# A change to a kernel

A Trainium2 kernel in raw Bass. Each change is traced through the code before it is run; then its result is given, and at the end why.

## The inputs

From the reference program:

~~~python
kernel_name = 'mk_dlrm_tower_d1_rec_r8_147a77'
~~~

The reference program's inputs, by name, type and shape:

~~~text
dense_ctx: float32 [512, 16]
ids: int32 [512, 16]
tbl_0: float32 [1250, 256]
tbl_1: float32 [1250, 256]
tbl_2: float32 [12500, 256]
tbl_3: float32 [1000, 256]
tbl_4: float32 [12500, 256]
tbl_5: float32 [1250, 256]
tbl_6: float32 [12500, 256]
tbl_7: float32 [1000, 256]
tbl_8: float32 [1250, 256]
tbl_9: float32 [1250, 256]
tbl_10: float32 [1250, 256]
tbl_11: float32 [12500, 256]
tbl_12: float32 [12500, 256]
tbl_13: float32 [1250, 256]
tbl_14: float32 [12500, 256]
tbl_15: float32 [12500, 256]
W_top1: float32 [64, 512]
b_top1: float32 [512]
W_top2: float32 [512, 256]
b_top2: float32 [256]
W_top3: float32 [256, 1]
L0_rec_Ws: float32 [3, 16, 256]
L0_rec_bs: float32 [3, 16]
~~~

## The kernel

This version passes the check below. Lines that stand in the diff are not repeated here, as marked.

~~~python
from contextlib import ExitStack
import numpy as np
import concourse.bass as bass
from concourse import mybir
F32 = mybir.dt.float32
I32 = mybir.dt.int32
ACT = mybir.ActivationFunctionType
ALU = mybir.AluOpType
AX = mybir.AxisListType
B, F, E = 512, 16, 256
P = 128
GB = P // F
NT = 4
TR = P // NT
# ... lines 15 to 34 stand in the diff
    with ctx:
        def sb(name, shape, dt=F32):
            return ctx.enter_context(nc.sbuf_tensor(name, shape, dt))
        def pb(name, shape):
            return ctx.enter_context(nc.psum_tensor(name, shape, F32))
        def sem(name):
            return ctx.enter_context(nc.semaphore(name))
        ids_sb = sb("ids_sb", [P, B // GB], I32)
        vocab_sb = sb("vocab_sb", [P, 3])
# ... lines 44 to 85 stand in the diff
        dense_in = sem("dense_in")
# ... lines 87 to 93 stand in the diff
        dve_products = sem("dve_products")
        pool_products = sem("pool_products")
        yd_ready = sem("yd_ready")
        yd_read = sem("yd_read")
        y_ready = sem("y_ready")
        y_summed = sem("y_summed")
        z_diag_ready = sem("z_diag_ready")
        z0_ready = sem("z0_ready")
        zx_ready = sem("zx_ready")
# ... lines 103 to 130 stand in the diff
            sp.dma_start(ids_sb[:], ids).then_inc(ids_in, 16)
            sp.dma_start(vocab_sb[:], vocab).then_inc(ids_in, 16)
            for tile, src in ((ident_sb, ident), (w0_sb, w0), (w1a_sb, w1a), (w2a_sb, w2a),
                              (bias_sb, bias), (mask_g_sb, mask_g), (mask_j_sb, mask_j),
                              (spread_sb[0], spread0), (spread_sb[1], spread1)):
                sp.dma_start(tile[:], src).then_inc(consts_in, 16)
            for tile, src in ((sel_sb, sel), (w1_sb, w1), (b1_sb, b1), (w2_sb, w2), (b2_sb, b2),
                              (w3_sb, w3)):
# ... lines 139 to 242 stand in the diff
            def link(ins):
                chain[0] += 1
                ins.then_inc(dve_step, 1)
                dve.wait_ge(dve_step, chain[0])
            dve.wait_ge(ids_in, 32)
            link(dve.tensor_scalar(idneg[:], ids_sb[:], 0.0, vocab_sb[:, 0:1], ALU.is_lt, ALU.mult))
            link(dve.tensor_tensor(idf[:], ids_sb[:], idneg[:], ALU.add))
            link(dve.tensor_scalar(idneg[:], idf[:], 0.0, vocab_sb[:, 1:2], ALU.max, ALU.min))
# ... lines 251 to 361 stand in the diff
                for r in range(2):
                    for c in range(EC):
# ... lines 364 to 422 stand in the diff
    p = np.arange(P)
    first = np.concatenate([[0], np.cumsum(VOCAB)[:-1]])
    vocab = np.stack([np.tile(v, GB) for v in (np.array(VOCAB), np.array(VOCAB) - 1, first)],
                     axis=1).astype(f32)
    def halves(low, high):
        w = np.zeros((EC, P, TR), f32)
        for at, l in ((0, low), (F, high)):
            if l is not None:
                w[:, :, at:at + F] = a["L0_rec_Ws"][l].T.reshape(EC, P, F)
        return w.transpose(1, 0, 2)
    row, tile = p % TR, p // TR
    same = tile[:, None] == tile[None, :]
    low = row < F
    sel = np.zeros((P, 3, 80), f32)
    for l, rows in ((0, low), (1, low), (2, ~low)):
        sel[p[rows], l, 32 * l + row[rows] % F] = 1
    bs = a["L0_rec_bs"]
    w1 = np.zeros((P, H1), f32)
    for l in range(4):
        w1[32 * l:32 * l + F] = a["W_top1"][F * l:F * l + F]
    return {
        "table": np.concatenate([a[f"tbl_{f}"] for f in range(F)], axis=0),
        "ids": a["ids"].reshape(B // GB, P).T, "vocab": vocab,
        "ident": np.eye(P, dtype=f32),
        "mask_g": (row[:, None] % F == np.arange(F)).astype(f32),
        "mask_j": (tile[:, None] == np.arange(NT)).astype(f32),
        "spread0": (same & low[:, None] & low[None, :]).astype(f32),
        "spread1": (same & low[:, None] & ~low[None, :]).astype(f32),
        "sel": sel,
        "w0": halves(0, 0), "w1a": halves(1, None), "w2a": halves(None, 2),
        "bias": np.stack([np.tile(np.concatenate([bs[0], bs[0]]), NT),
                          np.tile(np.concatenate([bs[1], bs[2]]), NT)], axis=1),
        "w1": w1, "b1": a["b_top1"].reshape(H1 // P, P).T,
        "w2": a["W_top2"].reshape(H1 // P, P, H2).transpose(1, 0, 2),
        "b2": a["b_top2"].reshape(H2 // P, P).T,
        "w3": a["W_top3"].reshape(H2 // P, P).T,
        "dense": a["dense_ctx"].T,
    }
def kernel(**inputs):
    import concourse.bacc as bacc
    from concourse.bass_utils import run_bass_kernel_spmd
    nc = bacc.Bacc("TRN2", target_bir_lowering=False, num_devices=1)
    arrays, args = {}, {}
    for name, v in layout(inputs).items():
        v = np.ascontiguousarray(v)
        arrays[f"in_{name}"] = v
        args[name] = nc.dram_tensor(f"in_{name}", v.shape, mybir.dt.from_np(v.dtype),
                                    kind="ExternalInput").ap()
    out = nc.dram_tensor("out_0", (1, B), F32, kind="ExternalOutput").ap()
    build(nc, out=out, **args)
    r = run_bass_kernel_spmd(nc, [arrays], core_ids=[0])
    return r.results[0]["out_0"].reshape(B, 1)
~~~

## The check

Each version is built for the chip and then run in the instruction-level simulator with its race detector on. The run must end, and the outputs must be finite and agree with the reference within bounds. A version can fail by a data race, a semaphore race, a deadlock, NaN or inf, wrong values, a read of memory that it has not written, or a refusal by the build. The simulator fills memory that was never written with NaN and refuses most reads of bytes that still belong to an earlier tile.

## Change 1, to the kernel above

~~~diff
--- before.py
+++ after.py
@@ -15,20 +15,23 @@
 UB = NT * GB
 UC = UB * F
 NU = B // UB
-NB = NU // 2
-BT = 2 * GB
+NV = 4
 EC = E // P
 PAIRS = F * (F - 1) // 2
 QB = GB // 2
 YC = QB * PAIRS
-NS = NB + 1
+NS = NU + 1
 H1, H2 = 512, 256
+HC1, HC2 = H1 // P, H2 // P
 VOCAB = [1250, 1250, 12500, 1000, 12500, 1250, 12500, 1000, 1250, 1250, 1250, 12500, 12500, 1250,
          12500, 12500]
 FIRST_PAIR = [0] + [sum(F - k for k in range(1, d)) for d in range(1, F)]
-POOL_D = [1, 2]
+POOL_D = [1, 2, 9]
 DVE_D = [d for d in range(1, F) if d not in POOL_D]
-MID = 6
+CUT1, CUT2 = 2, 6
+ROWS = 80
+MLP = [(0, 8), (8, 4), (12, 4)]
+PER_MLP = 1 + HC1 + HC2 + 1
 def build(nc, table, ids, vocab, ident, mask_g, mask_j, spread0, spread1, sel, w0, w1a, w2a, bias,
           w1, b1, w2, b2, w3, dense, out):
     ctx = ExitStack()
@@ -44,42 +47,44 @@
         idf = sb("idf", [P, B // GB])
         idneg = sb("idneg", [P, B // GB])
         idx = sb("idx", [P, B // GB], I32)
-        X = [sb(f"X{p}", [P, 2 * NT, E]) for p in range(2)]
-        XT = [sb(f"XT{p}", [P, 2, EC, UC]) for p in range(2)]
+        X = sb("X", [P, NV, NT, E])
+        XT = sb("XT", [P, NV, EC, UC])
         XX = sb("XX", [P, 2, EC, UC])
         PR = sb("PR", [P, 2, EC, UB, PAIRS])
-        U = sb("U", [P, NS, BT, F])
-        relu_d = sb("relu_d", [P, NB, BT, F])
-        z_off = sb("z_off", [P, NB * BT])
-        z_diag = sb("z_diag", [P, BT])
-        z0 = sb("z0", [P, NB * BT])
-        zl = sb("zl", [P, NS + 1, BT])
-        zx = [sb(f"zx{k}", [P, BT, F]) for k in range(2)]
-        prod = sb("prod", [P, BT, F, F])
+        U = sb("U", [P, NS, GB, F])
+        relu_d = sb("relu_d", [P, NU, GB, F])
+        z_off = sb("z_off", [P, NU * GB])
+        z_diag = sb("z_diag", [P, GB])
+        z0 = sb("z0", [P, NU * GB])
+        zl = sb("zl", [P, NS + 1, GB])
+        zx = [sb(f"zx{k}", [P, GB, F]) for k in range(2)]
+        prod = sb("prod", [P, GB, F, F])
+        zeros = sb("zeros", [P, F * F])
         ident_sb = sb("ident_sb", [P, P])
         mask_g_sb = sb("mask_g_sb", [P, F])
         mask_j_sb = sb("mask_j_sb", [P, NT])
         spread_sb = [sb(f"spread{k}_sb", [P, P]) for k in range(2)]
-        sel_sb = sb("sel_sb", [P, 3, 80])
+        sel_sb = sb("sel_sb", [P, 3, ROWS])
         w0_sb = sb("w0_sb", [P, EC, TR])
         w1a_sb = sb("w1a_sb", [P, EC, TR])
         w2a_sb = sb("w2a_sb", [P, EC, TR])
         bias_sb = sb("bias_sb", [P, 2])
         bias2 = sb("bias2", [P, 1])
         w1_sb = sb("w1_sb", [P, H1])
-        b1_sb = sb("b1_sb", [P, H1 // P])
-        w2_sb = sb("w2_sb", [P, H1 // P, H2])
-        b2_sb = sb("b2_sb", [P, H2 // P])
-        w3_sb = sb("w3_sb", [P, H2 // P])
+        b1_sb = sb("b1_sb", [P, HC1])
+        w2_sb = sb("w2_sb", [P, HC1, H2])
+        b2_sb = sb("b2_sb", [P, HC2])
+        w3_sb = sb("w3_sb", [P, HC2])
         zj = sb("zj", [P, 3, B])
         H = sb("H", [P, B])
-        h1 = sb("h1", [P, H1 // P, B])
-        h2 = sb("h2", [P, H2 // P, B])
+        h1 = sb("h1", [P, HC1, B])
+        h2 = sb("h2", [P, HC2, B])
         y_sb = sb("y_sb", [1, B])
         T = pb("T", [P, EC, UC])
         Y = pb("Y", [P, 4, 512])
         YD = pb("YD", [P, 512])
-        ZB = pb("ZB", [P, BT, F * 2])
+        ZB = pb("ZB", [P, 512])
+        zb = ZB[:, 0:GB * F].rearrange("q (b g) -> q b g", b=GB)
         ids_in = sem("ids_in")
         consts_in = sem("consts_in")
         weights_in = sem("weights_in")
@@ -87,7 +92,7 @@
         index_ready = sem("index_ready")
         dve_step = sem("dve_step")
         bias2_ready = sem("bias2_ready")
-        gathered = [sem("gathered_even"), sem("gathered_odd")]
+        gathered = [sem(f"gathered{v}") for v in range(NV)]
         transposed = sem("transposed")
         xt_ready = sem("xt_ready")
         xx_ready = sem("xx_ready")
@@ -103,28 +108,37 @@
         zb_ready = sem("zb_ready")
         prod_ready = sem("prod_ready")
         stage_summed = sem("stage_summed")
+        tail_prod = sem("tail_prod")
+        tail_act = sem("tail_act")
+        tail_dve = sem("tail_dve")
         zj_ready = sem("zj_ready")
         h_cleared = sem("h_cleared")
-        h_psum = sem("h_psum")
-        h_ready = sem("h_ready")
-        h1_ready = sem("h1_ready")
-        h1_relu = sem("h1_relu")
-        h2_ready = sem("h2_ready")
-        h2_relu = sem("h2_relu")
-        out_ready = sem("out_ready")
-        y_copied = sem("y_copied")
+        mlp_psum = sem("mlp_psum")
+        mlp_sbuf = sem("mlp_sbuf")
         stored = sem("stored")
         def wait(eng, s, value):
             if not isinstance(value, int) or value > 0:
                 eng.wait_ge(s, value)
-        def slots(engine, body):
-            for p in range(2):
-                body(0, p, False, False)
-            with engine.Fori(1, NB // 2 - 1) as i:
-                for p in range(2):
-                    body(i, p, True, False)
-            for p in range(2):
-                body(NB // 2 - 1, p, True, p == 1)
+        def steps(engine, body):
+            for v in range(NV):
+                body(0, v)
+            with engine.Fori(1, NU // NV - 1) as i:
+                for v in range(NV):
+                    body(i, v)
+            for v in range(NV):
+                body(NU // NV - 1, v)
+        def mlp_psum_tiles(k, phase):
+            w = MLP[k][1] * UB
+            if k == len(MLP) - 1:
+                return ([ZB[0:ROWS, 0:w]], [Y[:, c, 0:w] for c in range(HC1)],
+                        [T[:, c, 0:w] for c in range(HC2)], [YD[0:1, 0:w]])[phase]
+            flat = T[:].rearrange("q c n -> q (c n)")
+            rows = (ROWS, P, P, 1)[phase]
+            return [flat[0:rows, c * w:(c + 1) * w] for c in range((1, HC1, HC2, 1)[phase])]
+        def before(n, limit):
+            return not isinstance(n, int) or n < limit
+        def after(n, limit):
+            return not isinstance(n, int) or n >= limit
         block = ctx.enter_context(nc.Block())
         @block.sync
         def _(sp):
@@ -139,104 +153,117 @@
                 sp.dma_start(tile[:], src).then_inc(weights_in, 16)
             sp.wait_ge(h_cleared, 1)
             sp.dma_start(H[96:96 + F, :], dense).then_inc(dense_in, 16)
-            sp.wait_ge(y_copied, 1)
+            sp.wait_ge(mlp_sbuf, PER_MLP * len(MLP))
             sp.dma_start(out, y_sb[:]).then_inc(stored, 16)
             sp.wait_ge(stored, 16)
-        def multiply(eng, p, u, d):
+        def multiply(eng, v, d):
             n = F - d
-            x = XT[p][:, u, :, :].rearrange("q c (b f) -> q (c b) f", f=F)
-            o = PR[:, u, :, :, :].rearrange("q c b s -> q (c b) s")
+            x = XT[:, v, :, :].rearrange("q c (b f) -> q (c b) f", f=F)
+            o = PR[:, v % 2, :, :, :].rearrange("q c b s -> q (c b) s")
             return eng.tensor_tensor(o[:, :, FIRST_PAIR[d]:FIRST_PAIR[d] + n], x[:, :, 0:n],
                                      x[:, :, d:F], ALU.mult)
         @block.gpsimd
         def _(pool):
             pool.wait_ge(index_ready, 1)
-            def gather(t):
-                wait(pool, transposed, 2 * (t - 1))
-                wait(pool, gathered[t % 2], 16 * 2 * NT * (t // 2))
-                for g in range(2 * NT):
+            def gather(n):
+                wait(pool, transposed, n - NV + 1)
+                wait(pool, gathered[n % NV], 16 * NT * (n // NV))
+                for g in range(NT):
                     pool.indirect_dma_start(
-                        out=X[t % 2][:, g, :], out_offset=None, in_=table,
+                        out=X[:, n % NV, g, :], out_offset=None, in_=table,
                         in_offset=bass.IndirectOffsetOnAxis(
-                            ap=idx[:, 2 * NT * t + g:2 * NT * t + g + 1], axis=0),
-                    ).then_inc(gathered[t % 2], 16)
+                            ap=idx[:, NT * n + g:NT * n + g + 1], axis=0),
+                    ).then_inc(gathered[n % NV], 16)
             gather(0)
             gather(1)
-            for t in range(NB):
-                for u in range(2):
-                    n = 2 * t + u
-                    pool.wait_ge(xt_ready, n + 1)
-                    wait(pool, y_ready, n - 1)
-                    for d in POOL_D:
-                        last = multiply(pool, t % 2, u, d)
-                    last.then_inc(pool_products, 1)
-                if t + 2 < NB:
-                    gather(t + 2)
+            for n in range(NU):
+                pool.wait_ge(xt_ready, n + 1)
+                wait(pool, y_ready, 2 * (n - 1))
+                for d in POOL_D:
+                    last = multiply(pool, n % NV, d)
+                last.then_inc(pool_products, 1)
+                if n + 2 < NU:
+                    gather(n + 2)
         @block.scalar
         def _(act):
-            def fill(i, p, u):
-                n = 4 * i + 2 * p + u
+            def fill(n, v):
                 act.wait_ge(transposed, n + 1)
-                if u == 0:
-                    wait(act, dve_products, n - 2)
-                    wait(act, pool_products, n - 2)
-                    wait(act, yd_ready, n)
-                act.activation(XT[p][:, u, :, :], T[:], ACT.Copy).then_inc(xt_ready, 1)
+                wait(act, dve_products, n - NV + 1)
+                wait(act, pool_products, n - NV + 1)
+                wait(act, yd_ready, n - NV + 2)
+                act.activation(XT[:, v, :, :], T[:], ACT.Copy).then_inc(xt_ready, 1)
                 wait(act, yd_ready, n - 1)
-                act.activation(XX[:, u, :, :], T[:], ACT.Square).then_inc(xx_ready, 1)
-            def read_yd(n, t, u):
+                act.activation(XX[:, v % 2, :, :], T[:], ACT.Square).then_inc(xx_ready, 1)
+            def read_yd(n):
                 act.wait_ge(yd_ready, n + 1)
-                act.activation(relu_d[:, bass.ds(t, 1), u * GB:(u + 1) * GB, :], YD[:, 0:P],
-                               ACT.Relu, bias=bias_sb[:, 0:1]).then_inc(yd_read, 1)
-                act.activation(U[:, bass.ds(t, 1), u * GB:(u + 1) * GB, :], YD[:, P:2 * P],
-                               ACT.Copy).then_inc(yd_read, 1)
-            def sum_y(n, u):
-                act.wait_ge(y_ready, n + 1)
+                act.activation(relu_d[:, bass.ds(n, 1), :, :], YD[:, 0:P], ACT.Relu,
+                               bias=bias_sb[:, 0:1]).then_inc(yd_read, 1)
+                act.activation(U[:, bass.ds(n, 1), :, :], YD[:, P:2 * P], ACT.Copy)\
+                    .then_inc(yd_read, 1)
+            def sum_y(n, parity):
                 for r in range(2):
+                    act.wait_ge(y_ready, 2 * n + r + 1)
                     for b in range(QB):
-                        y = Y[:, 2 * u + r, b * PAIRS:(b + 1) * PAIRS]
+                        y = Y[:, 2 * parity + r, b * PAIRS:(b + 1) * PAIRS]
                         last = act.activation(y, y, ACT.Relu, bias=bias2[:], scale=2.0,
                                               accum_out=z_off[:, bass.ds(n * GB + r * QB + b, 1)])
                 last.then_inc(y_summed, 1)
-            def sum_stage(s):
-                act.wait_ge(prod_ready, s + 1)
-                for b in range(BT):
+            def sum_prod(s, samples):
+                for b in samples:
                     q = prod[:, b, :, :]
                     last = act.activation(q, q, ACT.Relu, bias=bias_sb[:, 1:2],
                                           accum_out=zl[:, bass.ds(s + 1, 1), b:b + 1])
-                last.then_inc(stage_summed, 1)
-            fill(0, 0, 0)
+                return last
+            def mlp(k, phase, psum, whole):
+                u0, nu = MLP[k]
+                cols = slice(u0 * UB, (u0 + nu) * UB)
+                first, size = ((0, 1), (1, HC1), (1 + HC1, HC2), (1 + HC1 + HC2, 1))[phase]
+                for c in range(size):
+                    done = PER_MLP * k + first + (size if whole else c + 1)
+                    act.wait_ge(mlp_psum, done)
+                    if phase == 0:
+                        ins = act.activation(H[0:ROWS, cols], psum[c], ACT.Copy)
+                    elif phase == 1:
+                        ins = act.activation(h1[:, c, cols], psum[c], ACT.Relu,
+                                             bias=b1_sb[:, c:c + 1])
+                    elif phase == 2:
+                        ins = act.activation(h2[:, c, cols], psum[c], ACT.Relu,
+                                             bias=b2_sb[:, c:c + 1])
+                    else:
+                        ins = act.activation(y_sb[:, cols], psum[c], ACT.Copy)
+                    ins.then_inc(mlp_sbuf, 1)
+            fill(0, 0)
             act.wait_ge(consts_in, 16 * 9)
             act.wait_ge(bias2_ready, 1)
-            def slot(i, p, staged, last):
-                t = 2 * i + p
-                fill(i, p, 1)
-                read_yd(2 * t, t, 0)
-                if staged or p:
-                    sum_y(2 * t - 1, 1)
-                if not last:
-                    fill(i + p, 1 - p, 0)
-                read_yd(2 * t + 1, t, 1)
-                if staged:
-                    sum_stage(t - 2)
-                sum_y(2 * t, 0)
-            slots(nc.scalar, slot)
+            def step(i, v):
+                n = NV * i + v
+                if before(n, NU - 1):
+                    fill(n + 1, (v + 1) % NV)
+                if after(n, 1):
+                    read_yd(n - 1)
+                    sum_y(n - 1, (v - 1) % 2)
+                if isinstance(n, int) and n >= NU - NV:
+                    if n == NU - NV:
+                        act.wait_ge(weights_in, 16 * 6)
+                    mlp(0, n - (NU - NV), mlp_psum_tiles(0, n - (NU - NV)), True)
+                if after(n, 2):
+                    act.wait_ge(prod_ready, n - 1)
+                    sum_prod(n - 2, range(GB)).then_inc(stage_summed, 1)
+            steps(nc.scalar, step)
+            read_yd(NU - 1)
             sum_y(NU - 1, 1)
             act.wait_ge(yd_ready, NU + 1)
-            act.activation(U[:, NB, :, :], YD[:, 0:2 * P], ACT.Copy).then_inc(yd_read, 1)
-            for s in range(NS - 3, NS):
-                sum_stage(s)
-            act.wait_ge(weights_in, 16 * 6)
-            for c in range(H1 // P):
-                act.wait_ge(h1_ready, c + 1)
-                act.activation(h1[:, c, :], Y[:, c, :], ACT.Relu, bias=b1_sb[:, c:c + 1])\
-                    .then_inc(h1_relu, 1)
-            for c in range(H2 // P):
-                act.wait_ge(h2_ready, c + 1)
-                act.activation(h2[:, c, :], T[:, c, :], ACT.Relu, bias=b2_sb[:, c:c + 1])\
-                    .then_inc(h2_relu, 1)
-            act.wait_ge(out_ready, 1)
-            act.activation(y_sb[:], YD[0:1, :], ACT.Copy).then_inc(y_copied, 1)
+            act.activation(U[:, NU, :, :], YD[:, P:2 * P], ACT.Copy).then_inc(yd_read, 1)
+            for phase in range(2):
+                mlp(1, phase, mlp_psum_tiles(1, phase), True)
+            act.wait_ge(tail_prod, 1)
+            sum_prod(NS - 2, range(QB)).then_inc(tail_act, 1)
+            for phase in range(2, 4):
+                mlp(1, phase, mlp_psum_tiles(1, phase), True)
+            act.wait_ge(tail_prod, 2)
+            sum_prod(NS - 1, range(QB)).then_inc(tail_act, 1)
+            for phase in range(4):
+                mlp(2, phase, mlp_psum_tiles(2, phase), False)
         @block.vector
         def _(dve):
             chain = [0]
@@ -251,111 +278,131 @@
             dve.tensor_scalar(idx[:], idneg[:], vocab_sb[:, 2:3], None, ALU.add)\
                 .then_inc(index_ready, 1)
             dve.memset(H[:], 0.0).then_inc(h_cleared, 1)
+            link(dve.memset(zeros[:], 0.0))
             link(dve.memset(zl[:, 0, :], 0.0))
             dve.wait_ge(consts_in, 16 * 9)
             dve.tensor_scalar(bias2[:], bias_sb[:, 0:1], 2.0, None, ALU.mult)\
                 .then_inc(bias2_ready, 1)
+            def spread(dst, src):
+                dve.tensor_tensor(dst[:], src.broadcast_to([P, GB, F]),
+                                  mask_g_sb[:].rearrange("q (x g) -> q x g", x=1)
+                                  .broadcast_to([P, GB, F]), ALU.mult).then_inc(zx_ready, 1)
             def spread_z0(s):
-                dve.wait_ge(y_summed, 2 * s + 2)
-                dve.wait_ge(yd_read, 4 * s + 4)
+                dve.wait_ge(yd_read, 2 * s + 2)
                 dve.tensor_reduce(z_diag[:], relu_d[:, bass.ds(s, 1), :, :], axis=AX.X, op=ALU.add)\
                     .then_inc(z_diag_ready, 1)
+                dve.wait_ge(y_summed, s + 1)
                 dve.wait_ge(z_diag_ready, s + 1)
-                dve.tensor_tensor(z0[:, bass.ds(s * BT, BT)], z_off[:, bass.ds(s * BT, BT)],
+                dve.tensor_tensor(z0[:, bass.ds(s * GB, GB)], z_off[:, bass.ds(s * GB, GB)],
                                   z_diag[:], ALU.add).then_inc(z0_ready, 1)
+                wait(dve, zb_ready, s)
                 dve.wait_ge(z0_ready, s + 1)
-                wait(dve, zb_ready, s)
-                spread(zx[0], z0[:, bass.ds(s * BT, BT)].rearrange("q (b x) -> q b x", x=1))
+                spread(zx[0], z0[:, bass.ds(s * GB, GB)].rearrange("q (b x) -> q b x", x=1))
             def spread_zl(s):
-                wait(dve, stage_summed, s)
                 spread(zx[1], zl[:, bass.ds(s, 1), :].rearrange("q x b -> q b x"))
-            def spread(dst, src):
-                dve.tensor_tensor(dst[:], src.broadcast_to([P, BT, F]),
-                                  mask_g_sb[:].rearrange("q (x g) -> q x g", x=1)
-                                  .broadcast_to([P, BT, F]), ALU.mult).then_inc(zx_ready, 1)
-            def outer(s):
+            def outer(s, b0, b1):
+                nb = b1 - b0
+                return dve.tensor_tensor(
+                    prod[:, b0:b1, :, :],
+                    U[:, bass.ds(s, 1), b0:b1, :].rearrange("q x b f -> q b f x")
+                    .broadcast_to([P, nb, F, F]),
+                    zb[:, b0:b1, :].rearrange("q b (x g) -> q b x g", x=1)
+                    .broadcast_to([P, nb, F, F]), ALU.mult)
+            def sum_prod(s, samples):
+                for b in samples:
+                    q = prod[:, b, :, :].rearrange("q f g -> q (f g)")
+                    last = dve.scalar_tensor_tensor(
+                        out=q, in0=q, scalar=bias_sb[:, 1:2], in1=zeros[:], op0=ALU.add,
+                        op1=ALU.max, accum_out=zl[:, s + 1, b:b + 1])
+                last.then_inc(tail_dve, 1)
+            def spread_all(k, l):
+                u0, nu = MLP[k]
+                src = z0[:, u0 * GB:(u0 + nu) * GB] if l == 0 else \
+                    zl[:, u0 + l:u0 + l + nu, :].rearrange("q s b -> q (s b)")
+                dve.tensor_tensor(
+                    zj[:, l, u0 * UB:(u0 + nu) * UB].rearrange("q (n j b) -> q n j b", n=nu, j=NT),
+                    src.rearrange("q (n x b) -> q n x b", n=nu, x=1).broadcast_to([P, nu, NT, GB]),
+                    mask_j_sb[:].rearrange("q (x j y) -> q x j y", x=1, y=1)
+                    .broadcast_to([P, nu, NT, GB]), ALU.mult).then_inc(zj_ready, 1)
+            def products(v, distances):
+                for d in distances:
+                    last = multiply(dve, v, d)
+                return last
+            def step(i, v):
+                n = NV * i + v
+                dve.wait_ge(xt_ready, n + 1)
+                wait(dve, y_ready, 2 * (n - 1))
+                products(v, DVE_D[:CUT1])
+                if after(n, 2):
+                    spread_z0(n - 2)
+                    wait(dve, stage_summed, n - 2)
+                    spread_zl(n - 2)
+                products(v, DVE_D[CUT1:CUT2])
+                if after(n, 2):
+                    dve.wait_ge(zb_ready, n - 1)
+                    outer(n - 2, 0, GB).then_inc(prod_ready, 1)
+                products(v, DVE_D[CUT2:]).then_inc(dve_products, 1)
+                if isinstance(n, int) and n == NU - NV:
+                    for l in range(3):
+                        spread_all(0, l)
+            steps(nc.vector, step)
+            spread_z0(NU - 2)
+            dve.wait_ge(stage_summed, NU - 2)
+            spread_zl(NU - 2)
+            for l in range(3):
+                spread_all(1, l)
+            dve.wait_ge(zb_ready, NU - 1)
+            outer(NU - 2, 0, GB).then_inc(prod_ready, 1)
+            dve.wait_ge(prod_ready, NU - 1)
+            sum_prod(NU - 2, range(GB))
+            for s in range(NU - 1, NS):
+                dve.wait_ge(tail_dve, s - NU + 2)
+                wait(dve, tail_act, s - NU + 1)
+                spread_zl(s)
+                if s < NU:
+                    spread_z0(s)
+                else:
+                    dve.wait_ge(yd_read, 2 * NU + 1)
                 dve.wait_ge(zb_ready, s + 1)
-                wait(dve, stage_summed, s)
-                dve.tensor_tensor(
-                    prod[:],
-                    U[:, bass.ds(s, 1), :, :].rearrange("q x b f -> q b f x")
-                    .broadcast_to([P, BT, F, F]),
-                    ZB[:, :, 0:F].rearrange("q b (x g) -> q b x g", x=1)
-                    .broadcast_to([P, BT, F, F]), ALU.mult).then_inc(prod_ready, 1)
-            def products(n, p, u, distances):
-                for d in distances:
-                    last = multiply(dve, p, u, d)
-                return last
-            def spread_all(l):
-                if l == 0:
-                    dve.wait_ge(z0_ready, NB)
-                    src = z0[:]
-                else:
-                    dve.wait_ge(stage_summed, NB - 1 + l)
-                    src = zl[:, l:l + NB, :].rearrange("q s b -> q (s b)")
-                dve.tensor_tensor(
-                    zj[:, l, :].rearrange("q (n j b) -> q n j b", n=NU, j=NT),
-                    src.rearrange("q (n x b) -> q n x b", n=NU, x=1).broadcast_to([P, NU, NT, GB]),
-                    mask_j_sb[:].rearrange("q (x j y) -> q x j y", x=1, y=1)
-                    .broadcast_to([P, NU, NT, GB]), ALU.mult).then_inc(zj_ready, 1)
-            def slot(i, p, staged, last):
-                t = 2 * i + p
-                for u in range(2):
-                    n = 2 * t + u
-                    dve.wait_ge(xt_ready, n + 1)
-                    wait(dve, y_ready, n - 1)
-                    products(n, p, u, DVE_D[:MID])
-                    if staged and u == 0:
-                        spread_z0(t - 2)
-                        spread_zl(t - 2)
-                    products(n, p, u, DVE_D[MID:]).then_inc(dve_products, 1)
-                    if staged and u == 0:
-                        outer(t - 2)
-            slots(nc.vector, slot)
-            for s in range(NS - 3, NS):
-                if s < NB:
-                    spread_z0(s)
-                if s == NB - 1:
-                    spread_all(0)
-                spread_zl(s)
-                if s == NB:
-                    dve.wait_ge(yd_read, 2 * NU + 1)
-                outer(s)
-            spread_all(1)
-            spread_all(2)
-            dve.wait_ge(dense_in, 16)
-            dve.wait_ge(h_psum, 1)
-            dve.tensor_copy(H[0:80, :], ZB[:].rearrange("q b f -> q (b f)")[0:80, :])\
-                .then_inc(h_ready, 1)
+                outer(s, 0, QB).then_inc(tail_prod, 1)
+                outer(s, QB, GB).then_inc(prod_ready, 1)
+                if s == NU:
+                    spread_all(2, 0)
+                    spread_all(2, 1)
+                dve.wait_ge(prod_ready, s + 1)
+                sum_prod(s, range(QB, GB))
+            dve.wait_ge(tail_dve, 3)
+            dve.wait_ge(tail_act, 2)
+            spread_all(2, 2)
         @block.tensor
         def _(pe):
-            def transpose(i, p, u):
-                n = 4 * i + 2 * p + u
-                pe.wait_ge(gathered[p], 16 * 2 * NT * (i + 1))
+            def transpose(n, i, v):
+                pe.wait_ge(gathered[v], 16 * NT * (i + 1))
                 wait(pe, xt_ready, n)
                 wait(pe, xx_ready, n)
                 for c in range(EC):
                     for j in range(NT):
                         last = pe.transpose(T[:, c, j * P:(j + 1) * P],
-                                            X[p][:, u * NT + j, c * P:(c + 1) * P], ident_sb[:])
+                                            X[:, v, j, c * P:(c + 1) * P], ident_sb[:])
                 last.then_inc(transposed, 1)
-            def small(cols, weights, src):
-                terms = [(w, s, c) for w, s in zip(weights, src) for c in range(EC)]
+            def small(cols, terms):
+                terms = [(w, s, c) for w, s in terms for c in range(EC)]
                 for k, (w, s, c) in enumerate(terms):
                     for j in range(NT):
                         last = pe.matmul(YD[TR * j:TR * j + TR, cols:cols + P], w[:, c, :],
                                          s[:, c, j * P:(j + 1) * P], start=k == 0,
                                          stop=k == len(terms) - 1)
                 return last
-            def squares_and_u(n, p, u, first):
+            def squares_and_u(n, v):
                 pe.wait_ge(xt_ready, n + 1)
                 pe.wait_ge(xx_ready, n + 1)
                 wait(pe, yd_read, 2 * n)
-                small(0, [w0_sb], [XX[:, u, :, :]])
-                ws, xs = ([w1a_sb], [XT[p][:, u, :, :]]) if first else \
-                    ([w1a_sb, w2a_sb], [XT[p][:, u, :, :], XT[1 - p][:, u, :, :]])
-                small(P, ws, xs).then_inc(yd_ready, 1)
-            def contract(n, u):
+                small(0, [(w0_sb, XX[:, v % 2, :, :])])
+                terms = [(w1a_sb, XT[:, v, :, :])]
+                if after(n, 1):
+                    terms.append((w2a_sb, XT[:, (v - 1) % NV, :, :]))
+                small(P, terms).then_inc(yd_ready, 1)
+            def contract(n, parity):
                 pe.wait_ge(dve_products, n + 1)
                 pe.wait_ge(pool_products, n + 1)
                 wait(pe, y_summed, n - 1)
@@ -364,59 +411,79 @@
                         for j in range(NT):
                             b = GB * j + QB * r
                             last = pe.matmul(
-                                Y[TR * j:TR * j + TR, 2 * u + r, 0:YC], w0_sb[:, c, :],
-                                PR[:, u, c, b:b + QB, :].rearrange("q b s -> q (b s)"),
+                                Y[TR * j:TR * j + TR, 2 * parity + r, 0:YC], w0_sb[:, c, :],
+                                PR[:, parity, c, b:b + QB, :].rearrange("q b s -> q (b s)"),
                                 start=c == 0, stop=c == EC - 1)
-                last.then_inc(y_ready, 1)
+                    last.then_inc(y_ready, 1)
             def spread_rows(s, layers):
                 pe.wait_ge(zx_ready, 2 * s + len(layers))
                 wait(pe, prod_ready, s)
                 for k in layers:
-                    last = pe.matmul(ZB[:, :, 0:F], spread_sb[k][:], zx[k][:],
+                    last = pe.matmul(zb, spread_sb[k][:], zx[k][:],
                                      start=k == layers[0], stop=k == layers[-1])
                 last.then_inc(zb_ready, 1)
+            def mlp(k, phase, psum):
+                u0, nu = MLP[k]
+                cols = slice(u0 * UB, (u0 + nu) * UB)
+                done = PER_MLP * k
+                if phase == 0:
+                    pe.wait_ge(zj_ready, 3 * k + 3)
+                    for l in range(3):
+                        last = pe.matmul(psum[0], sel_sb[:, l, :], zj[:, l, cols], start=l == 0,
+                                         stop=l == 2)
+                    last.then_inc(mlp_psum, 1)
+                elif phase == 1:
+                    pe.wait_ge(mlp_sbuf, done + 1)
+                    for c in range(HC1):
+                        pe.matmul(psum[c], w1_sb[:, c * P:(c + 1) * P], H[:, cols], start=True,
+                                  stop=True).then_inc(mlp_psum, 1)
+                elif phase == 2:
+                    for c in range(HC2):
+                        for q in range(HC1):
+                            pe.wait_ge(mlp_sbuf, done + 2 + q)
+                            last = pe.matmul(psum[c], w2_sb[:, q, c * P:(c + 1) * P],
+                                             h1[:, q, cols], start=q == 0, stop=q == HC1 - 1)
+                        last.then_inc(mlp_psum, 1)
+                else:
+                    for c in range(HC2):
+                        pe.wait_ge(mlp_sbuf, done + 2 + HC1 + c)
+                        last = pe.matmul(psum[0], w3_sb[:, c:c + 1], h2[:, c, cols], start=c == 0,
+                                         stop=c == HC2 - 1)
+                    last.then_inc(mlp_psum, 1)
             pe.wait_ge(consts_in, 16 * 9)
             transpose(0, 0, 0)
-            def slot(i, p, staged, last):
-                t = 2 * i + p
-                transpose(i, p, 1)
-                squares_and_u(2 * t, p, 0, not staged and p == 0)
-                if staged:
-                    spread_rows(t - 2, [0, 1])
-                contract(2 * t, 0)
-                if not last:
-                    transpose(i + p, 1 - p, 0)
-                squares_and_u(2 * t + 1, p, 1, not staged and p == 0)
-                contract(2 * t + 1, 1)
-            slots(nc.tensor, slot)
+            transpose(1, 0, 1)
+            def step(i, v):
+                n = NV * i + v
+                if after(n, 1):
+                    contract(n - 1, (v - 1) % 2)
+                if isinstance(n, int) and n >= NU - NV:
+                    if n == NU - NV:
+                        pe.wait_ge(weights_in, 16 * 6)
+                        pe.wait_ge(dense_in, 16)
+                    pe.wait_ge(xx_ready, min(n + 2, NU))
+                    mlp(0, n - (NU - NV), mlp_psum_tiles(0, n - (NU - NV)))
+                if after(n, 2):
+                    spread_rows(n - 2, [0, 1])
+                squares_and_u(n, v)
+                if before(n, NU - 2):
+                    if isinstance(n, int) and n >= NU - NV:
+                        pe.wait_ge(mlp_sbuf, (1, 1 + HC1)[n - (NU - NV)])
+                    transpose(n + 2, i + (v + 2) // NV, (v + 2) % NV)
+            steps(nc.tensor, step)
+            spread_rows(NU - 2, [0, 1])
+            contract(NU - 1, 1)
             wait(pe, yd_read, 2 * NU)
-            for u in range(2):
-                last = small(u * P, [w2a_sb], [XT[1][:, u, :, :]])
-            last.then_inc(yd_ready, 1)
-            for s in range(NS - 3, NB):
-                spread_rows(s, [0, 1])
-            spread_rows(NB, [1])
-            pe.wait_ge(weights_in, 16 * 6)
-            pe.wait_ge(zj_ready, 3)
-            hp = ZB[:].rearrange("q b f -> q (b f)")[0:80, :]
-            for l in range(3):
-                last = pe.matmul(hp, sel_sb[:, l, :], zj[:, l, :], start=l == 0, stop=l == 2)
-            last.then_inc(h_psum, 1)
-            pe.wait_ge(h_ready, 1)
-            for c in range(H1 // P):
-                pe.matmul(Y[:, c, :], w1_sb[:, c * P:(c + 1) * P], H[:], start=True, stop=True)\
-                    .then_inc(h1_ready, 1)
-            for c in range(H2 // P):
-                for k in range(H1 // P):
-                    pe.wait_ge(h1_relu, k + 1)
-                    last = pe.matmul(T[:, c, :], w2_sb[:, k, c * P:(c + 1) * P], h1[:, k, :],
-                                     start=k == 0, stop=k == H1 // P - 1)
-                last.then_inc(h2_ready, 1)
-            for c in range(H2 // P):
-                pe.wait_ge(h2_relu, c + 1)
-                last = pe.matmul(YD[0:1, :], w3_sb[:, c:c + 1], h2[:, c, :], start=c == 0,
-                                 stop=c == H2 // P - 1)
-            last.then_inc(out_ready, 1)
+            small(P, [(w2a_sb, XT[:, NV - 1, :, :])]).then_inc(yd_ready, 1)
+            pe.wait_ge(mlp_sbuf, PER_MLP)
+            for phase in range(2):
+                mlp(1, phase, mlp_psum_tiles(1, phase))
+            spread_rows(NU - 1, [0, 1])
+            for phase in range(2, 4):
+                mlp(1, phase, mlp_psum_tiles(1, phase))
+            spread_rows(NU, [1])
+            for phase in range(4):
+                mlp(2, phase, mlp_psum_tiles(2, phase))
 def layout(inputs):
     f32 = np.float32
     a = {k: np.asarray(v) for k, v in inputs.items()}
~~~

### Trace

1. The hunks in order.
   - Constants: NB and BT go. NV=4, NS=17, POOL_D gains 9, MLP=[(0,8),(8,4),(12,4)], PER_MLP=1+4+2+1=8.
   - Tiles: X and XT become 4-slot rings. U, relu_d, zl, zx and prod are cut per unit. `zeros` is new. ZB is one flat bank with the view `zb`.
   - Semaphores: `gathered` has four, tail_* are new, and mlp_psum/mlp_sbuf replace the h1/h2/out group.
   - Helpers: `steps`, `mlp_psum_tiles`, `before`, `after`.
   - SP waits `mlp_sbuf` 24.
   - Pool gathers per unit.
   - ACT gets a new `step` and a tail.
   - DVE gets a new `step`, `spread_all(k, l)` and a tail that sums prod itself.
   - PE gets a new `step`, with MLP piece 0 interleaved at n=12..15.

2. Shapes: GB=8, UB=32, UC=512, NU=16. PSUM is T 2 banks, Y 4, YD 1 and ZB 1, so 8 in all. The large SBUF tiles are PR 60 KiB and X and XT 16 KiB each, with the rest small, well under the limit.

3. Is the X ring safe? `gather(n)` waits transposed n-3. Slot n%4 was last read by transpose n-4, which makes the count n-3. For n=4 that is 1, which is transpose 0. PE waits `16 * NT * (i + 1)` on the slot's own semaphore, and Pool waits for the earlier total before reusing it. The Trainium skill's DMA page warns that two in-flight transfers on one semaphore can meet a partial wait. Here only the full total of four is waited on, and the next batch starts after it.

4. XT slot n-4 is read by the products of n-4 (count n-3), by squares n-4 and, through `XT[:, (v - 1) % NV]`, by squares n-3 (yd_ready n-2). `fill` waits n-3, n-3 and n-2. XX slot n-2 needs yd_ready n-1, which is waited. PR slot n%2 needs contract n-2, two increments each, so 2(n-1), which is waited. All three match.

5. The start. PE: transpose(0), then transpose(1), which needs xt_ready 1 and xx_ready 1. ACT's `fill(0, 0)` comes first and gives both. PE step 0: squares 0, then transpose 2, which needs fill(1). ACT step 0 performs fill(1) after transposed 2. This runs on.

6. Y banks: contract raises y_ready once per r, and ACT reads bank 2·parity+r after 2n+r+1. Meanwhile PE writes only other banks. Reuse waits y_summed n-1, meaning sum_y(n-2). No bank is shared at one time.

7. A middle trip, n=6. DVE: spread_z0(4), stage_summed 4, spread_zl(4), then `dve.wait_ge(zb_ready, n - 1)` = 5, then outer(4). PE step 6: contract(5), spread_rows(4), which waits zx_ready 10 and prod_ready 4 and raises zb_ready to 5. ACT then sums unit 4 after prod_ready 5. The circle closes forward, because PE has nothing between contract(5) and spread_rows(4) that depends on outer(4).

8. Now the first unrolled late step. `steps` runs 0..3, then Fori i=1,2 (n=4..11), then i=3, so n=12..15. At n=12 the condition `n >= NU - NV` first holds, and extra code appears on PE, ACT and DVE.

9. PE at n=12, in program order: contract(11); weights_in 96; dense_in 16; `pe.wait_ge(xx_ready, min(n + 2, NU))` = 14; then mlp(0, 0). Is xx_ready 14 reachable? Transpose(13) was issued in step 11, and ACT step 12 begins with fill(13), so yes. SP's dense load waits only for h_cleared, so dense_in arrives too.

10. What does mlp(0, 0) wait for? `pe.wait_ge(zj_ready, 3 * k + 3)` with k=0 is 3. zj_ready is raised only inside `spread_all`. The earliest calls are in DVE's step at `n == NU - NV`, after `products(v, DVE_D[CUT2:])`. So the three increments come at the very end of DVE step 12.

11. Can DVE reach the end of step 12? It must pass, in order: xt_ready 13; y_ready 22; spread_z0(10), needing yd_read 22, y_summed 11 and zb_ready 10; stage_summed 10; and then `dve.wait_ge(zb_ready, n - 1)` = 11. zb_ready is raised once per spread_rows. PE step n performs spread_rows(n-2), so steps 2..11 give s=0..9, a count of 10.

12. Who raises it to 11? Only spread_rows(10), called by PE step 12 under `if after(n, 2): spread_rows(n - 2, [0, 1])`. That stands after `mlp(0, n - (NU - NV), ...)` in the same step. PE takes its waits in program order, so spread_rows(10) cannot start before zj_ready reaches 3.

13. The cycle is therefore: PE holds at zj_ready ≥ 3 with 0 present; DVE holds at zb_ready ≥ 11 with 10 present. Could another increment break it? The tail calls of spread_all are later on DVE, and the tail spread_rows are later on PE. ACT at step 12 does fill(13), read_yd(11) and sum_y(11), then waits mlp_psum 1, which PE raises only after phase 0. Pool raises neither. Nothing breaks it.

14. The remaining places, briefly. MLP 0 in T uses w=256, so four chunks share two banks, and ACT waits for the whole phase, which keeps reads and writes apart. Piece 2 uses separate banks per chunk. Tail: zl[16] is awaited through tail_dve 2 and tail_act 1, and zl[17] through 3 and 2. zx[1] is rewritten for s=15 after zb_ready 15. The new `scalar_tensor_tensor` reads SBUF operands only, all spanning 128 partitions. These hold as far as printed.

15. Weighing. The data ordering found in steps 3 to 7 and 14 gives no race. The wait cycle of step 13 depends on program order alone and is met on every schedule at unit 12, before any output is stored. The forecast is a deadlock: PE on zj_ready, DVE on zb_ready, ACT on mlp_psum.

Verdict before the run: it deadlocks (chance of passing: 3 in 100).

### Result

The version deadlocked.

~~~text
DeadlockException: Deadlock detected!
simulate(): machine quiescent with 39 timeline(s) still parked — deadlock:
  core 0 I-1415: parked on SemWait { wait: SyncWait { sync_type: semaphore, id: 123, ant_name: Some("zb_ready"), wait_mode: sem_ge_imm, wait_value: Some(11), wait_reg: None }, receive_overhead_ns: 7 }
  core 0 I-2108: parked on SemWait { wait: SyncWait { sync_type: semaphore, id: 129, ant_name: Some("zj_ready"), wait_mode: sem_ge_imm, wait_value: Some(3), wait_reg: None }, receive_overhead_ns: 29 }
[cut]
~~~

## Trying a fix

Step 13 of the trace found this cycle: I-1415 is DVE's wait for `zb_ready` 11, I-2108 PE's for `zj_ready` 3; the rest is cut. Piece 0's spreads must precede the `zb_ready` wait; their data is ready after `spread_zl(10)`, and no other piece has this inversion.

~~~diff
--- before.py
+++ after.py
@@ -338,4 +338,7 @@
                     wait(dve, stage_summed, n - 2)
                     spread_zl(n - 2)
+                if isinstance(n, int) and n == NU - NV:
+                    for l in range(3):
+                        spread_all(0, l)
                 products(v, DVE_D[CUT1:CUT2])
                 if after(n, 2):
@@ -343,7 +346,4 @@
                     outer(n - 2, 0, GB).then_inc(prod_ready, 1)
                 products(v, DVE_D[CUT2:]).then_inc(dve_products, 1)
-                if isinstance(n, int) and n == NU - NV:
-                    for l in range(3):
-                        spread_all(0, l)
             steps(nc.vector, step)
             spread_z0(NU - 2)
~~~

DVE raises `zj_ready` to 3 after waits met by step 11, so PE passes `mlp(0, 0)` and reaches `spread_rows(10)`. `z0_ready` 11 and `stage_summed` 10 cover units 0 to 7 and `zl` up to 9. No count or space changes. The tail's counts close; risks it hid are the accumulator of `scalar_tensor_tensor` and PE writing a bank of `T` while ACT still reads another chunk of it in pieces 0 and 1. A pass is likelier than not. Chance of passing: 70 in 100.

The patched version failed with a data race.

~~~text
PsumBankConflict: PSUM bank conflict (core 0): PE WRITE(T) and the earlier Activation READ(T) both use PSUM bank 0, partitions 0-31, and nothing orders them: the earlier instruction is Activation instruction #275 and engine PE is only synchronized with Activation instructions through #274. Two engines may not access one 2048-byte PSUM bank within the same 32-partition quadrant at the same time, reads included and whether or not their bytes overlap (here partitions 0-127 on Activation and 0-0 on PE): the bank is one single-ported RAM per partition and the hardware does not arbitrate. On trn2 the NEFF runs to completion and NRT reports TRAINIUM_NC_ERROR_TYPE_PSUM_COLLISION (NRT_EXEC_COMPLETED_WITH_ERR, code 1004), a colliding read can return corrupted data and a colliding Activation or DVE write is mostly dropped; measured for every pairing of a PE write, an Activation read or write and a DVE read or write in one block, clean across quadrants and across banks. Order the two with a semaphore wait, or put them on different banks. (neuron-cc's scheduler fences such pairs, in a pass concou
~~~

### A second try, on top of the first

The first fault is gone; this race is the one it hid. In the message, cut at its end, PE writes partition 0 of bank 0 of `T`: the one-row phase 3 matmul, likely piece 0. Activation #275 is unordered; PE is synchronized through #274. Piece 0's `h2` chunks fill columns 0 to 255 and 256 to 511 of that bank. The change's wait `done + 2 + HC1 + c` is 6 for `c` 0, covering the first read, while the second may run. Piece 1 shares a bank alike, and its phase 2 starts after one of four `h1` reads. In pieces 0 and 1, PE must await every read of the preceding phase; piece 2 has separate banks and keeps its waits.

~~~diff
--- before.py
+++ after.py
@@ -441,5 +441,5 @@
                     for c in range(HC2):
                         for q in range(HC1):
-                            pe.wait_ge(mlp_sbuf, done + 2 + q)
+                            pe.wait_ge(mlp_sbuf, done + 1 + (q + 1 if k == len(MLP) - 1 else HC1))
                             last = pe.matmul(psum[c], w2_sb[:, q, c * P:(c + 1) * P],
                                              h1[:, q, cols], start=q == 0, stop=q == HC1 - 1)
@@ -447,5 +447,5 @@
                 else:
                     for c in range(HC2):
-                        pe.wait_ge(mlp_sbuf, done + 2 + HC1 + c)
+                        pe.wait_ge(mlp_sbuf, done + 1 + HC1 + (c + 1 if k == len(MLP) - 1 else HC2))
                         last = pe.matmul(psum[0], w3_sb[:, c:c + 1], h2[:, c, cols], start=c == 0,
                                          stop=c == HC2 - 1)
~~~

Phase 2 now waits for 5 and 13 and phase 3 for 7 and 15 in pieces 0 and 1. ACT reaches those counts in one `mlp` call whose only waits are on `mlp_psum` counts that PE has already raised, so no cycle opens. Accesses to `Y`, `YD` and `ZB` are fenced by whole banks. What remains open is the value `scalar_tensor_tensor` leaves in its accumulator, so a pass is likely, not certain. Chance of passing: 80 in 100.

The patched version passed the check.

The pass confirms that both faults are gone and that the accumulator of `scalar_tensor_tensor` gives values within bounds; the patched version was not run on a chip. The two patches together cure both. The overlap that the second one removes, in phase 3 of pieces 0 and 1 and in phase 2 of piece 1, is the one that puts PE and ACT on one bank. Piece 1's new waits were not tested alone. That PE must await every read is more than the bank rule asks in piece 0's phase 2: it writes only the first bank of `T`, so the rule asks for the reads of chunks 0 and 1, and the wait for all four already stood before `transpose(15)`.

## Why change 1 failed

Each engine meets its waits in program order, so a producer must not stand behind a wait that only the consumer's later code can meet; the code gives this, and a chip would hang too. Before the change, `spread_rows(NB, [1])` preceded `zj_ready`.

The Trainium skill's PSUM page forbids two engines one bank and quadrant at once, even at disjoint bytes. Each MLP chunk formerly filled its own bank.

The trace in hindsight. The forecast was right. Steps 10 to 13 decided it, and their awaited values (11 and 3) match the message; the present counts (10 and 0) come from the code, since the printed lines do not give them.

Step 14 is false where it says "ACT waits for the whole phase, which keeps reads and writes apart". ACT does wait, but PE does not wait for ACT's whole phase. In piece 1, w=128 puts all four chunks in T's first bank, and phase 2 starts at `mlp_sbuf` 10, while ACT may still read chunks 1 to 3. In piece 0, phase 3 starts at 6, with chunk 1 possibly unread in bank 0. Step 15's "gives no race" falls with it.

The second run showed the phase 3 form of this fault, once the cycle was gone. The phase 2 form in piece 1 was not reported by a run; it follows from the code. The patched version waits 13 there, and 7 and 15 before phase 3.

To carry over. When a phase is interleaved into a software pipeline, write each engine's order for the first step that has it and check that its producer is not behind a wait that the consumer's later code must meet. Where its PSUM chunks share a bank, check also that the writer waits for every earlier access by another engine to the bank and quadrant that it writes.
